# A change to a kernel

A Trainium2 kernel in raw Bass. Each change is traced through the code before it is run; then its result is given, and at the end why.

## The inputs

From the reference program:

~~~python
kernel_name = 'mk_seq_postln_d1_jaxref_r8_4b2c8f'
~~~

The reference program's inputs, by name, type and shape:

~~~text
L0_attn_hidden: float32 [4, 1024, 128]
L0_attn_norm1_w: float32 [128]
L0_attn_norm2_w: float32 [128]
L0_attn_g_wq: float32 [128, 128]
L0_attn_g_kv_down: float32 [128, 32]
L0_attn_g_k_up: float32 [32, 32]
L0_attn_g_v_up: float32 [32, 32]
L0_attn_g_wo: float32 [128, 128]
L0_attn_l_wq: float32 [128, 128]
L0_attn_l_wk: float32 [128, 32]
L0_attn_l_wv: float32 [128, 32]
L0_attn_l_wo: float32 [128, 128]
L0_ffn_sg_w: float32 [256, 128]
L0_ffn_su_w: float32 [256, 128]
L0_ffn_sd_w: float32 [128, 256]
L0_ffn_router_w: float32 [8, 128]
L0_ffn_routing_bias: float32 [8]
L0_ffn_wg: float32 [8, 256, 128]
L0_ffn_wu: float32 [8, 256, 128]
L0_ffn_wd: float32 [8, 128, 256]
~~~

## The kernel

This version passes the check below. Parts that the changes do not touch are left out, as marked.

~~~python
import math
from contextlib import ExitStack
import concourse.bass as bass
from concourse import mybir
F32 = mybir.dt.float32
U32 = mybir.dt.uint32
F16 = mybir.dt.float16
ALU = mybir.AluOpType
ACT = mybir.ActivationFunctionType
AX = mybir.AxisListType
P = 128
D = 128
HEADS = 16
GROUPS = 4
HD = 8
REP = HEADS // GROUPS
# ... lines 17 to 19 left out
TILES = B * TPB
WINDOW = 32
CT = 4
CN = CT * P
CHUNKS = TILES // CT
# ... lines 25 to 27 left out
VW = 32
EXPERTS = 8
# ... lines 30 to 36 left out
LN_EPS = 1e-05
BANK = 512
def nth(steps, name):
    return steps.index(name) + 1
LAYERS = 2
SLOT_COLS = 2 * BANK
RING_SLOTS = 2
PROB_SLOTS = 6
# ... lines 45 to 57 left out
LAST_LOCALS = 4
OUTSIDE = -61440.0
OUTSIDE_GAIN = 2.0 ** 15
POST = 3
LAST_POST = 2
# ... lines 63 to 67 left out
SHARE_TILES = tuple(CT * n for n in SHARE_CHUNKS)
TILES_SO_FAR = tuple(sum(SHARE_TILES[:n + 1]) for n in range(SHARES))
SHARE_FIRST = (0,) + TILES_SO_FAR[:-1]
POSITIONS = 2 * TILES + EXPERTS
SHARE_ENDS = tuple(2 * tiles - EXPERTS for tiles in TILES_SO_FAR[:-1]) + (POSITIONS,)
SHARE_BEGINS = (0,) + SHARE_ENDS[:-1]
SHARE_POSITIONS = tuple(end - begin for begin, end in zip(SHARE_BEGINS, SHARE_ENDS))
# ... lines 75 to 78 left out
LISTS = tuple(EXPERTS * (part + 1) for part in range(SHARES))
# ... lines 80 to 83 left out
ENDS = 16
# ... lines 85 to 107 left out
FIRST_STEP = -29
# ... lines 109 to 142 left out
FILL_PAIRS = [c * CT // 2 + pair for c in FILLED for pair in range(CT // 2)]
# ... lines 144 to 152 left out
class Steps:
    def __init__(self, engine, steps, semaphore, value):
        self.engine, self.steps, self.semaphore, self.value = engine, steps, semaphore, value
    def __call__(self, name, instruction, *operands):
        before = self.value(nth(self.steps, name) - 1)
        if not isinstance(before, int) or before:
            self.engine.wait_ge(self.semaphore, before)
        instruction(*operands).then_inc(self.semaphore, 1)
# ... lines 161 to 175 left out
def choose(dve, st, v, part, p_dve, ranked, stage):
    step = Steps(dve, P_DVE[part], p_dve, lambda n: n)
    tiles, positions, begin, entries = SHARE_TILES[part], SHARE_POSITIONS[part], SHARE_BEGINS[part], LISTS[part]
# ... lines 179 to 182 left out
    prob, is_, place, pick1, others, pick2, picks, slot = (
        v[n][:, 0:tiles, :] for n in ("prob", "is_", "place", "pick1", "others", "pick2", "picks", "slot"))
    top1, first, top2, total, slot1, slot2 = (
# ... lines 186 to 188 left out
    index, marked, table, base = st["index"], st["marked"], st["table"], v["base"]
# ... lines 190 to 207 left out
        step("first1", dve.tensor_reduce, first, place, AX.X, ALU.max)
# ... lines 209 to 224 left out
        for n, shift in enumerate(SHIFTS[part]):
# ... lines 226 to 254 left out
    if stage == "left":
        last_list = part * EXPERTS
        if part:
            if part == FINAL:
                second = ends[0][:, ENDS + EXPERTS:ENDS + 2 * EXPERTS]
# ... lines 260 to 271 left out
        for n, shift in enumerate(END_SHIFTS[part]):
# ... lines 273 to 286 left out
        step("place", dve.scalar_tensor_tensor, block, block, start[:, 0:1], st["numbers"][:, 0:positions], ALU.add, ALU.add)
        step("row", dve.tensor_scalar, st["row_table"][:, of_stage], block, float(P), None, ALU.mult)
        step("owners", dve.tensor_tensor, owners, per_entry(block, EXPERTS), per_position(st["regions"], EXPERTS), ALU.is_ge)
    if stage == "experts":
# ... lines 291 to 293 left out
        if part < FINAL:
# ... lines 295 to 297 left out
            step("newly", dve.tensor_tensor, newly, clipped[:, 1:entries + 1], clipped[:, 0:entries], ALU.subtract)
# ... lines 299 to 302 left out
    if stage == "weights":
        step("total", dve.tensor_tensor, total, top1, top2, ALU.add)
        step("inverse", dve.reciprocal, total, total)
        step("weight2", dve.tensor_tensor, marked[:, of_part, WEIGHT], top2, total, ALU.mult)
        step("gain", dve.tensor_tensor, top1, top1, top2, ALU.subtract)
        step("weight1", dve.tensor_tensor, marked[:, of_part, GAIN_AT], top1, total, ALU.mult)
def slot_order():
    order, step, local = [], FIRST_STEP, iter((1, b, qt) for b in range(B) for qt in range(TPB))
    banks = {}
    def add_local(bank):
        nonlocal step
        tile = next(local)
        step += PAUSES.get(tile, 0)
        order.append((tile, None, None, step))
        banks[tile] = bank
    for j, (b, qt) in enumerate((b, qt) for b in range(B) for qt in range(TPB)):
        start, inside = step, list(LOCAL_INSIDE.get((b, qt), []))
        banks[0, b, qt] = j % 2
        step += PAUSES.get((0, b, qt), 0)
        for kt in [qt] + list(range(qt)):
# ... lines 323 to 326 left out
            for pair in range(2):
                order.append(((0, b, qt), kt, pair, step))
# ... lines 329 to 335 left out
def attention_layers(nc, st):
# ... lines 337 to 340 left out
    chunk_of = {(layer, b, c + t): (layer, b, c) for layer, b, c in CHUNK_ORDER for t in range(SMALL.get((layer, b, c), CT))}
    halves_before = [sum(-(-SMALL.get(chunk, CT) // 2) for chunk in CHUNK_ORDER[:k]) for k in range(len(CHUNK_ORDER) + 1)]
# ... lines 343 to 345 left out
    for n, (tile, kt, pair, step) in enumerate(order):
        if kt is None:
            weighed_in.append((step + BAND_LAG, 0, n, tile, kt))
        elif pair:
# ... lines 350 to 357 left out
    tiles.sort(key=last_step.get)
    QTILES = len(tiles)
# ... lines 360 to 364 left out
    slots = [(position[tile], kt, pair) for tile, kt, pair, _ in order]
# ... lines 366 to 385 left out
    for q in range(QTILES):
        begin = max(last_weighed[q] + (LAST_POST if q >= QTILES - LAST_LOCALS else POST), added_step[-1] + 1 if q else FIRST_STEP)
        project_at[begin] = q
        added_step.append(begin)
    before = {}
    for q in sorted(range(QTILES), key=first_weighed.get):
        before[q] = next((p for p in sorted(range(QTILES), key=first_weighed.get, reverse=True)
# ... lines 393 to 397 left out
    def size_of(chunk):
        return SMALL.get(chunk, CT)
# ... lines 400 to 402 left out
        return PREPARE_SMALL if chunk in SMALL else PREPARE_FIRST if chunk == (0, 0, CT) else PREPARE_LOCAL if chunk[0] else PREPARE
    def stages_beside(starts, route_starts=()):
# ... lines 405 to 408 left out
        for chunk, start in zip(CHUNK_ORDER, starts):
            for when, *stage in table_of(chunk):
                if stage[0] in ("send_values", "spread_keys") and not chunk[0]:
                    continue
                beside.setdefault(start + when, []).append((chunk, *stage))
        return beside
    def banks_of(starts, route_starts=()):
# ... lines 416 to 419 left out
        for s in sorted(beside):
            for chunk, *stage in beside[s]:
                if stage[0] not in SIDE_MOVES:
                    continue
                bank = free_from.index(min(free_from))
# ... lines 425 to 433 left out
    for layer, b, c in CHUNK_ORDER[len(starts):]:
# ... lines 435 to 437 left out
        start = max(starts[-1] + SPACING + START_DELAYS.get((layer, b, c), 0), ready)
# ... lines 439 to 441 left out
    for chunk, start in zip(CHUNK_ORDER, starts):
# ... lines 443 to 452 left out
    for first, entries in ((starts[-1], FILL), (slot_step[N - LAST_LOCALS], FILL_END)):
        for when, *stage in entries:
            fills.setdefault(first + when, []).append(stage)
    STEPS_ALL = range(math.floor(min(beside)), math.ceil(max(max(beside), max(fills), added_step[-1])) + 1)
    ROPE = ["cosine", "sine_even", "sine_odd", "values"]
    NORM = ["head_sum", "head_mean", "head_square", "head_product", "head_factor", "head_scale", "normed"]
    SUM, SPLITS, PAIRINGS = 6, PARTS, 3
    with ExitStack() as ctx:
        def sb(name, shape, dt=F32):
            return ctx.enter_context(nc.sbuf_tensor(name, shape, dt))
        def ps(name, shape, dt=F32):
            return ctx.enter_context(nc.psum_tensor(name, shape, dt))
        def sem(name):
            return st["sem"](name)
# ... lines 467 to 470 left out
        sums = sb("sums", [P, REP, P // VW, VW])
        on = sb("on", [P, P // VW, REP, HD])
# ... lines 473 to 479 left out
        def scores_at(n, at_col, width):
            first = n % RING_SLOTS * SLOT_COLS + at_col
            return ps_s[:, first:first + width]
        def probs_at(n, at_col, width):
            first = n % PROB_SLOTS * SLOT_COLS + at_col
            return prob[:, first:first + width]
# ... lines 486 to 497 left out
        mean, rstd, spare = (sb(n, [P, CT]) for n in ("mean", "rstd", "spare"))
# ... lines 499 to 505 left out
        choice, half, weights = st["choice"], st["half"], st["weights"]
# ... lines 507 to 509 left out
        fill_gates, fill_silus, fill_ups, fill_hiddens, fill_downs, fill_moves, fill_adds = (
            sem(n) for n in ("fill_gates", "fill_silus", "fill_ups", "fill_hiddens", "fill_downs", "fill_moves", "fill_adds"))
        by_head = pairs[:].rearrange("p t s g i d -> p (t s g) i d")
        scored, exped, shut, banded, weighed = (sem(n) for n in ("scored", "exped", "shut", "banded", "weighed"))
        sums_turned, inverses, heads_ready, heads_turned, y_ready, added = (
            sem(n) for n in ("sums_turned", "inverses", "heads_ready", "heads_turned", "y_ready", "added"))
        squared, summed, logged, inverted = (sem(n) for n in ("squared", "summed", "logged", "inverted"))
        xn_ready, xt_turned, xt_ready, projected, rope, roped_ready = (
            sem(n) for n in ("xn_ready", "xt_turned", "xt_ready", "projected", "rope", "roped_ready"))
        head_squared, head_logged, head_inverted, norm, split, paired, turned, parts_out = (
            sem(n) for n in ("head_squared", "head_logged", "head_inverted", "norm", "split", "paired",
                             "turned", "parts_out"))
        values_out, keys_out = (sem(n) for n in ("values_out", "keys_out"))
        rows_cleared = sem("rows_cleared")
        r_loaded, r_dve, r_powered, r_turned, r_moved, r_logits, route_made = (
            sem(n) for n in ("r_loaded", "r_dve", "r_powered", "r_turned", "r_moved", "r_logits",
                             "route_made"))
        p_dve, p_exped, p_ranked = (st[n] for n in ("p_dve", "p_exped", "p_ranked"))
        R_STEPS = (["sum"] + [f"stats{t}" for t in range(CT)] + [f"moments{t}" for t in range(CT)]
                   + ["var_eps"] + [f"token{t}" for t in range(CT)] + ["logit"])
        TOKEN = f"token{CT - 1}"
        values_zeroed, blocks_zeroed, values_cleared, band_made, cleared = (
            sem(n) for n in ("values_zeroed", "blocks_zeroed", "values_cleared", "band_made", "cleared"))
# ... lines 533 to 535 left out
        def rope_value(k, h, name):
            return (halves_before[k] + h) * len(ROPE) + nth(ROPE, name)
        def norm_value(k, name):
            return k * len(NORM) + nth(NORM, name)
# ... lines 540 to 543 left out
        def turn_value(k, j):
            return turns_before(k) + (TURNS - 1, 0, 1).index(j) + 1
        def route_value(k, name):
            return k * len(R_STEPS) + nth(R_STEPS, name)
# ... lines 548 to 556 left out
        def fill_tokens(n):
            first = FILL_PAIRS[n] * 2 % CT
            return routed_tokens(FILL_PAIRS[n] * 2 // CT)[:, first:first + 2, :]
# ... lines 560 to 582 left out
        def at_every_step(attend, stages):
            for s in STEPS_ALL:
                for part, place in zip(attend, PLACES):
                    part(s)
                    for chunk, name, *where in beside.get(s + place, []):
                        if name in stages:
                            stages[name](chunk, chunk_number[chunk], *where)
                for name, n in fills.get(s, []):
# ... lines 591 to 643 left out
        def _(pool):
# ... lines 645 to 647 left out
            def square(chunk, k):
# ... lines 649 to 656 left out
                pool.tensor_tensor(sq[:, 0:size_of(chunk), :], x[:, tiles_of(chunk), :], x[:, tiles_of(chunk), :], ALU.mult
                                   ).then_inc(squared, 1)
                issued(squared, k + 1)
            def scale(chunk, k):
# ... lines 661 to 663 left out
                pool.tensor_tensor(xn[:, 0:n, :], x[:, tiles_of(chunk), :], rstd[:, 0:n].unsqueeze(2).to_broadcast([P, n, D]),
                                   ALU.mult).then_inc(xn_ready, 1)
                issued(xn_ready, k + 1)
            def add(chunk, k):
                cols = slice(0, size_of(chunk) * QK)
                pool.wait_ge(rope, rope_value(k, last_half(chunk), "sine_odd"))
                after(pool, norm, norm_value(k - 1, "normed"))
                pool.tensor_tensor(roped[:, cols], roped[:, cols], tsin[:, cols], ALU.add).then_inc(roped_ready, 1)
                issued(roped_ready, k + 1)
            def square_heads(chunk, k):
# ... lines 674 to 676 left out
                pool.tensor_tensor(sqh[:, cols], roped[:, cols], roped[:, cols], ALU.mult).then_inc(head_squared, 1)
# ... lines 678 to 718 left out
            def repeat_band():
# ... lines 720 to 728 left out
                pool.tensor_scalar(st["outside"], half_band[:], -OUTSIDE, OUTSIDE, ALU.mult, ALU.add).then_inc(band_made, 1)
                pool.tensor_scalar(st["outside_gain"], ident_half[:], OUTSIDE_GAIN, None, ALU.mult).then_inc(band_made, 1)
# ... lines 731 to 743 left out
            def make_route():
                pool.memset(half[:], -0.5).then_inc(route_made, 1)
# ... lines 746 to 758 left out
            def route_power(chunk, k):
                pool.wait_ge(r_dve, route_value(k, "var_eps"))
                pool.tensor_tensor(r_rstd[:], r_rstd[:], half[:, 0:CT], ALU.pow).then_inc(r_powered, 1)
                issued(r_powered, k + 1)
            def send(chunk, k, i):
# ... lines 764 to 770 left out
                pool.indirect_dma_start(
                    st["x_rows"], bass.IndirectOffsetOnAxis(ap=st["index"][:, t, n:n + 1], axis=0), st["marked"][:, t, :], None
                ).then_inc(st["dispatched"][part], 16)
                sent[part] = 16 * (i + 1)
            def fill_hidden(n):
# ... lines 776 to 780 left out
                pool.tensor_tensor(fill_hidden_to[n % FILL_BUFFERS], fill_up_to[n % FILL_BUFFERS], fill_gated_to[n % FILL_BUFFERS],
                                   ALU.mult).then_inc(fill_hiddens, 1)
# ... lines 783 to 808 left out
        def _(act):
            def invert(chunk, k):
# ... lines 811 to 813 left out
                act.activation(rstd[:, of], mean[:, of], ACT.Ln).then_inc(logged, 1)
                act.wait_ge(logged, k + 1)
                act.activation(rstd[:, of], rstd[:, of], ACT.Exp, scale=-0.5).then_inc(inverted, 1)
# ... lines 817 to 867 left out
        def _(dve):
            def refine(value, of, spare, semaphore, done, gain=1.0):
                steps = [(dve.tensor_tensor, spare, value, value, ALU.mult),
                         (dve.tensor_tensor, spare, spare, of, ALU.mult),
                         (dve.tensor_scalar, spare, spare, -0.5 * gain, 1.5 * gain, ALU.mult, ALU.add),
                         (dve.tensor_tensor, value, value, spare, ALU.mult)]
# ... lines 874 to 877 left out
            def sum_squares(chunk, k):
# ... lines 879 to 882 left out
                dve.tensor_scalar(mean[:, of], mean[:, of], 1.0 / D, RMS_EPS, ALU.mult, ALU.add).then_inc(summed, 1)
                if not k:
                    st["fold"]()
            def refine_tokens(chunk, k):
                dve.wait_ge(inverted, k + 1)
                of = slice(0, size_of(chunk))
                refine(rstd[:, of], mean[:, of], spare[:, of], summed, SUM * k + 2)
            def move_tokens(chunk, k):
# ... lines 891 to 897 left out
                dve.tensor_scalar(xt[:, cols], side_tokens(chunk)[:, cols], st["norm_w"][chunk[0]][:], None, ALU.mult
                                  ).then_inc(xt_ready, 1)
            def rotate(chunk, k, h):
# ... lines 901 to 904 left out
                after(dve, norm, norm_value(k - 1, "normed"))
                n = min(2, size_of(chunk) - 2 * h)
                pq = side_projected(chunk, h)[:, 0:n, 0:QK]
                half = pq.rearrange("p t (h i two) -> p t h i two", i=HD // 2, two=2)
# ... lines 909 to 912 left out
                dve.tensor_tensor(roped[:, cols].rearrange("p (t h d) -> p t h d", t=n, d=HD),
                                  pq.rearrange("p t (h d) -> p t h d", d=HD), cs, ALU.mult).then_inc(rope, 1)
                out = tsin[:, cols].rearrange("p (t h i two) -> p t h i two", t=n, i=HD // 2, two=2)
                sn = sin[:, tile:tile + n, :].rearrange("p t (i two) -> p t i two", two=2)
                for to in range(2):
                    dve.tensor_tensor(out[:, :, :, :, to], half[:, :, :, :, 1 - to],
                                      sn[:, :, :, to].unsqueeze(2).to_broadcast([P, n, QK // HD, HD // 2]),
                                      ALU.mult).then_inc(rope, 1)
# ... lines 921 to 931 left out
            def sum_heads(chunk, k):
# ... lines 933 to 936 left out
                dve.tensor_scalar(hs[:, of], hs[:, of], 1.0 / HD, RMS_EPS, ALU.mult, ALU.add).then_inc(norm, 1)
            def normalise(chunk, k):
# ... lines 939 to 943 left out
                dve.tensor_tensor(heads(sqh[:, cols]), heads(roped[:, cols]),
                                  hi[:, 0:n].unsqueeze(2).to_broadcast([P, n, HD]),
                                  ALU.mult).then_inc(norm, 1)
            def split_heads(chunk, k):
                dve.wait_ge(norm, norm_value(k, "normed"))
# ... lines 949 to 952 left out
                dve.tensor_tensor(by_head[:, of, 1, :], heads(sqh[:, cols]), by_head[:, of, 0, :], ALU.subtract
                                  ).then_inc(split, 1)
            def move_parts(chunk, k, j):
# ... lines 956 to 965 left out
                first, width = (c + 2 * j) * P, min(2, size_of(chunk) - 2 * j) * P
                dve.tensor_copy(qs[b % QUERY_BATCHES][:, :, first:first + width], side_parts(chunk, j)[:, :, 0:width]).then_inc(parts_out, 1)
            def turn_sums(q):
                dve.wait_ge(weighed, tile_weighed[q])
                after(dve, heads_ready, globals_before[q])
                dve.transpose(sums[:].rearrange("p r b v -> p (r b v)"), sums_bank(q).rearrange("p r q -> p (r q)")
                              ).then_inc(sums_turned, 1)
            def heads_of(q):
                dve.wait_ge(sums_turned, q + 1)
                inverse = sums_bank(q)[:, 0, 0:REP * P // VW].rearrange("p (r b) -> p r b", r=REP)
                dve.reciprocal(inverse, sums[:, :, :, HD]).then_inc(inverses, 1)
                dve.wait_ge(inverses, globals_before[q] + 1)
                after(dve, heads_turned, q)
                dve.tensor_tensor(on[:].rearrange("p b r d -> p r b d"), sums[:, :, :, 0:HD],
                                  inverse.unsqueeze(3).to_broadcast([P, REP, P // VW, HD]),
                                  ALU.mult).then_inc(heads_ready, 1)
# ... lines 982 to 984 left out
            def local_heads(q):
# ... lines 986 to 991 left out
                dve.tensor_tensor(ot[q % 2][:], values, local_inverse[q % 2][:], ALU.mult).then_inc(heads_turned, 1)
# ... lines 993 to 997 left out
            def band_of(n):
# ... lines 999 to 1001 left out
                dve.tensor_tensor(probs_at(n, 0, SLOT_COLS), probs_at(n, 0, SLOT_COLS), band[:], ALU.mult
# ... lines 1003 to 1019 left out
            def route_step(k):
                return Steps(dve, R_STEPS, r_dve, lambda n, k=k: k * len(R_STEPS) + n)
# ... lines 1022 to 1027 left out
            def route_stats(chunk, k):
                for t in range(CT):
                    route_step(k)(f"stats{t}", dve.bn_stats, r_stats[:, t, :], x[:, tiles_of(chunk).start + t, :])
            def route_moments(chunk, k):
                for t in range(CT):
                    route_step(k)(f"moments{t}", dve.bn_aggr, r_moments[:, t, :], r_stats[:, t, :])
                route_step(k)("var_eps", dve.tensor_scalar, r_rstd[:], r_moments[:, :, 1], LN_EPS, None, ALU.add)
            def route_token(chunk, k):
                dve.wait_ge(r_powered, k + 1)
                for t in range(CT):
                    of = x[:, tiles_of(chunk).start + t, :]
                    route_step(k)(f"token{t}", dve.tensor_scalar, of, of, r_moments[:, t, 0:1], r_rstd[:, t:t + 1],
                                  ALU.subtract, ALU.mult)
            def route_bias(chunk, k):
# ... lines 1042 to 1045 left out
                first = k * CT - SHARE_FIRST[part]
                route_step(k)("logit", dve.tensor_tensor, choice["logits"][part][:, first:first + CT, :], side_logits(chunk),
# ... lines 1048 to 1063 left out
        def _(pe, experts):
            side_free = [None] * SIDES
            open_tiles, weighed_locals = [], []
            def warm(*place):
                products, bank = WARM.get(place, (0, None))
# ... lines 1069 to 1137 left out
            def score(n):
                warm("score", n)
                q, kt, pair = slots[n]
                layer, b, qt = tiles[q]
                chunk = chunk_of[tiles[q]]
                if qt == chunk[2] and (kt == qt and pair == 0 or kt is None):
# ... lines 1144 to 1149 left out
                if layer:
# ... lines 1151 to 1160 left out
                    for m, (kb, at_query, width, at_col) in enumerate(blocks):
                        first = qt * P + at_query
                        last = pe.matmul(scores_at(n, at_col, REP * width).rearrange("p (r q) -> p r q", r=REP),
                                         kd[b % 2][:, kb, :], qs[b % QUERY_BATCHES][:, :, first:first + width],
# ... lines 1165 to 1167 left out
                for j in range(2):
                    g = 2 * pair + j
# ... lines 1170 to 1257 left out
            def attend_sums(s):
                for w in weigh_at.get(s, []):
# ... lines 1260 to 1264 left out
        st.update(added=added, exped=exped, fill_adds=fill_adds, attended=QTILES, scored=N)
        return streams
PAIRS = POSITIONS // 2
SHARE_PAIRS = tuple(end // 2 for end in SHARE_ENDS)
# ... lines 1269 to 1272 left out
SEQUENCE = [step for m in range(PAIRS + 1) for step in [("shared", j) for j, after in SHARED_AFTER.items() if after == m]
            + [("routed", m)] * (m < PAIRS)]
ROUTED_AT = {m: n for n, (kind, m) in enumerate(SEQUENCE) if kind == "routed"}
SHARED_AT = {j: n for n, (kind, j) in enumerate(SEQUENCE) if kind == "shared"}
EARLY_MARKS = {0: -1, 4: 5, 8: 7}
MARKED_AT = {EARLY_MARKS.get(m, ROUTED_AT[m] + 1): m // GROUP for m in range(0, PAIRS, GROUP)}
LATE_WORK = {0: ['sum', 'stats0'], 1: ['stats1', 'stats2', 'stats3', 'stats4'], 2: ['stats5', 'stats6', 'stats7', 'moments0', 'moments1', 'moments2'], 3: ['moments3', 'moments4', 'moments5', 'moments6', 'moments7', 'var_eps']}
# ... lines 1280 to 1284 left out
FINAL_SENDS = 13
POWER_AT = 0
PICK_AT = {1: {'blocks': 6, 'left': 6, 'ends': 7, 'starts': 7, 'past': 8, 'leaps': 8, 'rows': 8, 'experts': 9}, 2: {'prob': 10, 'first': 11, 'second': 12, 'third': 12, 'weights': 13, 'totals': 14, 'scan': 14, 'slots': 14, 'slot1': 14, 'slot2': 14, 'blocks': 15, 'left': 16, 'ends': 17, 'starts': 20, 'past': 20, 'leaps': 21, 'rows': 21, 'experts': 23}}
TURN_AT = {c: SHARED_AT[c * CT // 2] - 3 for c in range(LATE) if c not in FILLED} | {
    c: LATE_TURNS[c - LATE] for c in range(LATE, CHUNKS)}
# ... lines 1290 to 1307 stand in the diff
    with ExitStack() as ctx:
        def sb(name, shape, dt=F32):
            return ctx.enter_context(nc.sbuf_tensor(name, shape, dt))
        def ps(name, shape, dt=F32):
            return ctx.enter_context(nc.psum_tensor(name, shape, dt))
        def sem(name):
            return st["sem"](name)
# ... lines 1315 to 1325 left out
        acc = sb("acc", [P, TILES, D])
        chosen_y = [sb(f"chosen_y{f}", [P, CT, 2, D]) for f in range(CHUNKS)]
        result = [sb(f"result{p}", [P, CT, D]) for p in range(RESULTS)]
        stats = [sb(f"stats{f}", [P, CT, 6]) for f in range(CHUNKS)]
        moments = [sb(f"moments{f}", [P, CT, 2]) for f in range(CHUNKS)]
        rstd, shift = ([sb(f"{n}{f}", [P, CT]) for f in range(CHUNKS)] for n in ("rstd", "shift"))
# ... lines 1332 to 1338 left out
        x_loaded, l_dve, l_powered, l_tokens, l_logits = (
            sem(n) for n in ("x_loaded", "l_dve", "l_powered", "l_tokens", "l_logits"))
        p_dve, p_exped, p_ranked = (st[n] for n in ("p_dve", "p_exped", "p_ranked"))
        marks_read = sem("marks_read")
        y_sent = [sem(f"y_sent{part}") for part in range(SHARES)]
        rows_turned, rows_moved, tokens_turned, tokens_moved = (
            sem(n) for n in ("rows_turned", "rows_moved", "tokens_turned", "tokens_moved"))
        gates, silus, hiddens, downs, y_out, weights_copied = (
# ... lines 1347 to 1352 stand in the diff
        def after(engine, semaphore, value):
            if value > 0:
                engine.wait_ge(semaphore, value)
        def part_of(m):
            return sum(m >= end for end in SHARE_PAIRS)
        def sent_of(m):
# ... lines 1359 to 1364 stand in the diff
            return ps_gu[n % 2][:, 0]
        def up(n):
            return ps_gu[n % 2][:, 1]
        def turned_at(step):
            return [c for c, when in TURN_AT.items() if when == step]
        TURNED = sorted(TURN_AT, key=TURN_AT.get)
        streams = {}
        @of_engine(streams, "sync")
        def _(sp):
            sp.dma_start(x_in[:], st["hidden_tiles"][:, late, :]).then_inc(x_loaded, 16)
            def load_chosen(part):
# ... lines 1376 to 1382 stand in the diff
                    after(sp, p_dve[part_of(m)], picked(part_of(m), "row"))
                    sp.load(row_at, st["row_table"][0:1, 2 * m:2 * (m + GROUP)])
                    first_rows = [sp.snap(r, min_val=0, max_val=(X_BLOCKS - 1) * P) for r in row_at]
                if m in SHARE_PAIRS:
                    sp.wait_ge(dispatched[part_of(m)], 16 * 2 * SHARE_TILES[part_of(m)])
                after(sp, rows_turned, m - RING + 1)
                after(sp, marks_read, len(MARKS) * ((m - RING) // GROUP + 1))
                for t in range(2):
                    sp.dma_start(rows[:, m % RING, t, :], x_rows[bass.ds(first_rows[2 * (m % GROUP) + t], P), :]
# ... lines 1392 to 1399 stand in the diff
                pool.wait_ge(l_dve, nth(LATE_STEPS, "var_eps"))
                pool.tensor_tensor(l_rstd[:], l_rstd[:], st["half"][:], ALU.pow).then_inc(l_powered, 1)
            def dispatch():
                pool.wait_ge(p_dve[FINAL], picked(FINAL, "index2"))
                pool.wait_ge(l_tokens, LATE_TILES)
                for t in range(SHARE_FIRST[FINAL], TILES):
                    for k in range(2):
                        pool.indirect_dma_start(
                            x_rows, bass.IndirectOffsetOnAxis(ap=index[:, t, k:k + 1], axis=0), st["marked"][:, t, :], None
                        ).then_inc(dispatched[FINAL], 16)
            def send_y(m):
                pool.wait_ge(y_out, ROUTED_AT[m] + 1)
                for t in range(2):
                    pool.indirect_dma_start(
# ... lines 1414 to 1421 stand in the diff
                    pool.indirect_dma_start(
                        x_rows, bass.IndirectOffsetOnAxis(ap=index[:, t, k:k + 1], axis=0), st["marked"][:, t, :], None
                    ).then_inc(dispatched[1], 16)
            dispatch_rest()
            for m in range(PAIRS):
                if m == POWER_AT:
                    late_power()
                if m == FINAL_SENDS:
                    dispatch()
                for f in [f for f in results if POWER_BEFORE.get(f) == m]:
                    power(f)
# ... lines 1433 to 1438 stand in the diff
            copied_at = [[act.alloc_register(f"copied{s}_{k}") for k in range(2 * GROUP)] for s in range(2)]
            weights_at = {}
            def silu(n):
                act.wait_ge(gates, n + 1)
# ... lines 1443 to 1449 left out
            def move_tokens(c):
                act.wait_ge(tokens_turned, TURNED.index(c) + 1)
                act.activation(tokens_t[:, chunk(c), :], ps_x[:], ACT.Copy).then_inc(tokens_moved, 1)
            def copy_weights(m):
# ... lines 1454 to 1460 left out
                if m >= 2:
                    act.wait_ge(gates, ROUTED_AT[m - 2] + 1)
                for t, e in enumerate(weights_at[m]):
                    act.activation(expert_weights[m % 2][:, t, :], weights[:, bass.ds(e, 2 * FF)], ACT.Copy
# ... lines 1465 to 1476 stand in the diff
                                   scale=rstd[f][:, t:t + 1]).then_inc(f_result, 1)
            def late_tokens(begin, end):
                act.wait_ge(l_dve, nth(LATE_STEPS, "shift"))
                for t in range(begin, end):
# ... lines 1481 to 1485 left out
            for step in STEPS:
# ... lines 1487 to 1492 left out
                    late_tokens(*LATE_TOKENS[step])
                for c in turned_at(step):
                    move_tokens(c)
                if step == LATE_EXP_AT:
# ... lines 1497 to 1503 stand in the diff
            def late_step():
                return Steps(dve, LATE_STEPS, l_dve, lambda n: n)
            def late_step_of(name):
                step = late_step()
# ... lines 1508 to 1510 left out
                elif name == "var_eps":
                    step(name, dve.tensor_scalar, l_rstd[:], l_moments[:, :, 1], LN_EPS, None, ALU.add)
                else:
                    t = int(name[-1])
                    if name.startswith("stats"):
                        step(name, dve.bn_stats, l_stats[:, t, :], x[:, LATE * CT + t, :])
# ... lines 1517 to 1525 stand in the diff
                    step(f"moments{t}", dve.bn_aggr, moments[f][:, t, :], stats[f][:, t, :])
            def multiply(n):
                dve.wait_ge(silus, n + 1)
                after(dve, downs, n - 1)
                to = hidden_t[n % 2][:].rearrange("p f t n -> p (f t n)")
                dve.tensor_tensor(to, up(n), gated[n % 2][:], ALU.mult).then_inc(hiddens, 1)
            def move_y(n):
                dve.wait_ge(downs, n + 1)
                kind, m = SEQUENCE[n]
                if kind == "routed":
                    dve.wait_ge(marks_read, len(MARKS) * (m // GROUP + 1))
                    dve.tensor_tensor(y[m][:], ps_y[n % 2][:], of_weight[:, m, :].unsqueeze(2).to_broadcast([P, 2, D]), ALU.mult
                                      ).then_inc(y_out, 1)
                    return
                pair = slice(2 * m, 2 * m + 2)
                dve.tensor_tensor(acc[:, pair, :], x[:, pair, :], ps_y[n % 2][:], ALU.add).then_inc(y_out, 1)
            def read_marks(g):
                pairs = slice(g * GROUP, (g + 1) * GROUP)
                step = Steps(dve, MARKS, marks_read, lambda n: g * len(MARKS) + n)
# ... lines 1545 to 1549 left out
                of = rows[:, g * GROUP % RING:g * GROUP % RING + GROUP, :, :]
                step("is_first", dve.tensor_tensor, is_first[:], of[:, :, :, FIRST_EXPERT],
                     choice["expert"][:, 2 * g * GROUP:2 * (g + 1) * GROUP].rearrange("p (m t) -> p m t", t=2), ALU.is_equal)
                step("to_row", dve.scalar_tensor_tensor, to_row[:, pairs, :], is_first[:], -1.0, of[:, :, :, TO_ROW], ALU.mult,
# ... lines 1554 to 1564 stand in the diff
            for n in (-1, *STEPS):
                if 0 <= n < len(SEQUENCE):
                    multiply(n)
                if n in MARKED_AT:
                    read_marks(MARKED_AT[n])
                if 0 <= n - LAST < len(SEQUENCE):
# ... lines 1571 to 1576 stand in the diff
                    late_step_of(name)
                if n == LATE_SHIFT:
                    dve.wait_ge(l_powered, 1)
                    late_step()("shift", dve.scalar_tensor_tensor, l_shift[:], l_moments[:, :, 0], -1.0, l_rstd[:], ALU.mult, ALU.mult)
                if n == LOGITS_AT:
# ... lines 1582 to 1588 left out
                        dve.wait_ge(p_ranked[part], 1)
                    choose(dve, st, choice, part, p_dve[part], [ps_r[:, 1 + k] for k in range(2)], stage)
                for f in [f for f, when in GATHERED_AT.items() if when == n]:
                    combine(f, n)
                for f in results:
# ... lines 1594 to 1601 stand in the diff
            weights_at, side_moved = {}, {}
            def side_free():
                for semaphore, value in side_moved.values():
                    pe.wait_ge(semaphore, value)
            def load_weights(m):
# ... lines 1607 to 1612 left out
            def gate_up(n):
# ... lines 1614 to 1617 left out
                else:
                    pe.wait_ge(tokens_moved, TURNED.index(2 * m // CT) + 1)
# ... lines 1620 to 1636 left out
            def turn_tokens(c):
                side_free()
                side_moved["tokens"] = (tokens_moved, TURNED.index(c) + 1)
# ... lines 1640 to 1642 left out
            def down(n):
                kind, m = SEQUENCE[n]
                pe.wait_ge(hiddens, n + 1)
                after(pe, y_out, n - 1)
# ... lines 1647 to 1660 left out
            for n in STEPS:
# ... lines 1662 to 1669 left out
                for part in [part for part, at in PICK_AT.items() if at.get("weights", -2) + 1 == n]:
# ... lines 1671 to 1674 left out
                if n == LOGITS_AT:
                    pe.wait_ge(tokens_moved, TURNED.index(CHUNKS - 1) + 1)
# ... lines 1677 to 1687 left out
def setup_phase(nc, ins, st):
    with ExitStack() as ctx:
        down_t, up = st["down_t"], st["up"]
        ps_w = ctx.enter_context(nc.psum_tensor("ps_w", [P, 2 * KV], F32))
        latent_loaded, made = (st["sem"](n) for n in ("latent_loaded", "made"))
        folded = st["folded"]
        streams = {}
        first = [
# ... lines 1696 to 1701 left out
        second = [
# ... lines 1703 to 1709 left out
        def _(sp):
# ... lines 1711 to 1714 left out
            for to, of in second:
                sp.dma_start(to, of).then_inc(st["local_loaded"], 16)
        @of_engine(streams, "scalar")
        def _(act):
            for n, (to, of) in enumerate(first):
# ... lines 1720 to 1748 left out
def program(nc, ins, out):
    with ExitStack() as ctx:
        def sb(name, shape, dt=F32):
            return ctx.enter_context(nc.sbuf_tensor(name, shape, dt))
        st = {
            "sem": lambda name: ctx.enter_context(nc.semaphore(name)),
# ... lines 1755 to 1767 left out
        st.update(down_t=folding[0:32, 0:D], up=folding[0:32, D:D + 2 * KV], outside_gain=folding[:, 0:P // 2].bitcast(F16),
                  outside=folding[:, P // 2:P // 2 + KEYS].bitcast(F16), folded=ctx.enter_context(nc.semaphore("folded")))
        st.update(
            weights=sb("weights", [P, (1 + EXPERTS) * WEIGHTS]),
            constants=sb("constants", [P, CONSTANTS]),
            **{n: [ctx.enter_context(nc.semaphore(f"{n}{part}")) for part in range(SHARES)] for n in ("p_dve", "p_exped", "p_ranked")},
            expert_ins=ins, global_loaded=ctx.enter_context(nc.semaphore("global_loaded")),
            x_second=ctx.enter_context(nc.semaphore("x_second")), local_loaded=ctx.enter_context(nc.semaphore("local_loaded")), x_loaded=[ctx.enter_context(nc.semaphore(f"x_in_batch{b}")) for b in range(B)],
            choice=choice_tiles(sb), half=sb("half", [P, SHARE_TILES[FINAL]]),
            x=st["marked"][:, :, 0:D], ids=sb("ids", [P, TILES]), index=sb("index", [P, TILES, 2], U32),
# ... lines 1778 to 1787 left out
        st.update(rank=views["rank"], numbers=views["numbers"], regions=views["regions"], first_slots=views["first_slots"],
                  origins=[views["origins"], views["origins_twice"], views["origins_thrice"]],
                  multiples=views["multiples"].rearrange("p (e m) -> p e m", e=EXPERTS))
        st.update(rows=sb("rows", [P, RING, 2, ROW]),
                  rows_loaded=[ctx.enter_context(nc.semaphore(f"rows_loaded{p}")) for p in range(RING)])
# ... lines 1793 to 1839 left out
def kernel(**inputs):
# ... lines 1841 to 1878 left out
    return run_bass_kernel_spmd(nc, [arrays], core_ids=[0]).results[0]["out"]
~~~

## The check

Each version is built for the chip and then run in the instruction-level simulator with its race detector on. The run must end, and the outputs must be finite and agree with the reference within bounds. A version can fail by a data race, a semaphore race, a deadlock, NaN or inf, wrong values, a read of memory that it has not written, or a refusal by the build. The simulator fills memory that was never written with NaN and refuses most reads of bytes that still belong to an earlier tile.

## Change 1, to the kernel above

~~~diff
--- before.py
+++ after.py
@@ -1290,18 +1290,24 @@
 GATHERED_AT = {0: 35, 1: 36, 3: 38, 2: 39, 4: 41, 5: 43, 6: 47, 7: 49}
 LAST = 1
 AHEAD = 2
-END_AT = {0: (36, 36), 1: (37, 37), 3: (39, 40), 2: (40, 41), 4: (42, 44), 5: (44, 44), 6: (48, 48), 7: (50, 50)}
+END_AT = {0: (36, 36), 1: (37, 37), 3: (39, 40), 2: (40, 41), 4: (42, 44), 5: (44, 44), 6: (48, 48), 7: (49, 50)}
 SHIFT_AT = {0: 39, 1: 40, 3: 43, 2: 43, 4: 45, 5: 45, 6: 50, 7: 51}
 POWER_BEFORE = {0: 28, 1: 30, 3: 32, 2: 33}
 RESULTS = 4
+CLOSING = CHUNKS - 1
+HALVED = CHUNKS - 2
 STEPS = range(0, len(SEQUENCE) + 7)
 def expert_phase(nc, ins, out, st):
     x, ident, weights, choice = (st[k] for k in ("x", "ident", "weights", "choice"))
     index, table, x_rows, dispatched = (st[k] for k in ("index", "table", "x_rows", "dispatched"))
     late = slice(LATE * CT, CHUNKS * CT)
     MARKS = ["is_first", "to_row", "gain", "weight"]
-    END = (["first", "second"] + [f"{name}{t}" for pair in range(CT // 2) for name in ("stats", "moments")
-                                  for t in range(2 * pair, 2 * pair + 2)] + ["var_eps", "shift"])
+    def end_names(f):
+        sums = {CLOSING: [], HALVED: ["first0", "second0", "first1", "second1"]}.get(f, ["first", "second"])
+        return sums + [f"{name}{t}" for pair in range(CT // 2) for name in ("stats", "moments")
+                       for t in range(2 * pair, 2 * pair + 2)] + (["shift"] if f != CLOSING else [])
+    END = [end_names(f) for f in range(CHUNKS)]
+    LAST_MOMENTS = f"moments{CT - 1}"
     LATE_TILES = (CHUNKS - LATE) * CT
     LATE_STEPS = (["sum"] + [f"stats{t}" for t in range(LATE_TILES)] + [f"moments{t}" for t in range(LATE_TILES)]
                   + ["var_eps", "shift", "logit"])
@@ -1347,6 +1353,7 @@
             sem(n) for n in ("gates", "silus", "hiddens", "downs", "y_out", "weights_copied"))
         chosen = [sem(f"chosen{f}") for f in range(CHUNKS)]
         f_dve = [sem(f"f_dve{f}") for f in range(CHUNKS)]
+        closing_sums, halved = sem("closing_sums"), sem("halved")
         f_rstd, f_result, out_stored = sem("f_rstd"), sem("f_result"), [sem(f"out_stored{p}") for p in range(RESULTS)]
         results = sorted(SHIFT_AT, key=SHIFT_AT.get)
         powers = results
@@ -1359,6 +1366,10 @@
             return sum(m >= end for end in SENT_PAIRS)
         def chunk(c):
             return slice(c * CT, (c + 1) * CT)
+        def store(queue, f, begin, end):
+            place = results.index(f) % RESULTS
+            queue.dma_start(out.rearrange("b (t p) d -> p (b t) d", p=P)[:, f * CT + begin:f * CT + end, :],
+                            result[place][:, begin:end, :]).then_inc(out_stored[place], 16)
         def routed(n):
             return SEQUENCE[n][0] == "routed"
         def gate(n):
@@ -1376,7 +1387,11 @@
                 sp.wait_ge(y_sent[part], 16 * 2 * sum(sent_of(m) == part for m in range(PAIRS)))
                 for f in [f for f in GATHERED_AT if SHARE_FIRST[part] <= f * CT < TILES_SO_FAR[part]]:
                     of = y_rows[2 * f * CN:2 * (f + 1) * CN, :].rearrange("(t p k) d -> p t k d", p=P, k=2)
-                    sp.dma_start(chosen_y[f][:], of).then_inc(chosen[f], 16)
+                    if f == HALVED:
+                        sp.dma_start(chosen_y[f][:, 0:2], of[:, 0:2]).then_inc(chosen[f], 16)
+                        sp.dma_start(chosen_y[f][:, 2:CT], of[:, 2:CT]).then_inc(halved, 16)
+                    else:
+                        sp.dma_start(chosen_y[f][:], of).then_inc(chosen[f], 16)
             row_at = [sp.alloc_register(f"row{k}") for k in range(2 * GROUP)]
             for m in range(RING, PAIRS):
                 if m % GROUP == 0:
@@ -1392,8 +1407,10 @@
                                  ).then_inc(rows_loaded[m % RING], 16)
             for part in range(SHARES):
                 load_chosen(part)
+            sp.wait_ge(f_result, CT * CHUNKS)
+            store(sp, CLOSING, 2, CT)
             for p in range(RESULTS):
-                sp.wait_ge(out_stored[p], 16 * CHUNKS // RESULTS)
+                sp.wait_ge(out_stored[p], 16 * (CHUNKS // RESULTS + (p == results.index(CLOSING) % RESULTS)))
         @of_engine(streams, "gpsimd")
         def _(pool):
             def late_power():
@@ -1414,8 +1431,15 @@
                         y_rows, bass.IndirectOffsetOnAxis(ap=to_row[:, m, t:t + 1], axis=0), y[m][:, t, :], None
                     ).then_inc(y_sent[sent_of(m)], 16)
             def power(f):
-                pool.wait_ge(f_dve[f], nth(END, "var_eps"))
-                pool.tensor_tensor(rstd[f][:], rstd[f][:], st["half"][:, 0:CT], ALU.pow).then_inc(f_rstd, 1)
+                pool.wait_ge(f_dve[f], nth(END[f], LAST_MOMENTS))
+                pool.scalar_tensor_tensor(rstd[f][:], moments[f][:, :, 1], LN_EPS, st["half"][:, 0:CT], ALU.add, ALU.pow).then_inc(f_rstd, 1)
+            def sum_closing():
+                of = acc[:, chunk(CLOSING), :]
+                pool.wait_ge(chosen[CLOSING], 16)
+                pool.wait_ge(y_out, SHARED_AT[2 * CLOSING + 1] + 1)
+                pool.tensor_tensor(of, of, chosen_y[CLOSING][:, :, 0, :], ALU.add).then_inc(closing_sums, 1)
+                pool.wait_ge(closing_sums, 1)
+                pool.tensor_tensor(of, of, chosen_y[CLOSING][:, :, 1, :], ALU.add).then_inc(closing_sums, 1)
             def dispatch_rest():
                 for i in range(SENT_INSIDE, 2 * SHARE_TILES[1]):
                     t, k = SHARE_FIRST[1] + i // 2, i % 2
@@ -1433,6 +1457,8 @@
                 send_y(m)
             for f in results:
                 if f not in POWER_BEFORE:
+                    if f == HALVED:
+                        sum_closing()
                     power(f)
         @of_engine(streams, "scalar")
         def _(act):
@@ -1465,12 +1491,11 @@
                                    ).then_inc(weights_copied, 1)
             def store_result(f):
                 place = results.index(f)
-                act.wait_ge(f_result, CT * (place + 1))
-                act.dma_start(out.rearrange("b (t p) d -> p (b t) d", p=P)[:, chunk(f), :], result[place % RESULTS][:]
-                              ).then_inc(out_stored[place % RESULTS], 16)
+                act.wait_ge(f_result, CT * (place + 1) if f != CLOSING else CT * place + 2)
+                store(act, f, 0, CT if f != CLOSING else 2)
             def normed(f):
                 place = results.index(f)
-                act.wait_ge(f_dve[f], nth(END, "shift"))
+                act.wait_ge(f_dve[f], nth(END[f], "shift"))
                 after(act, out_stored[place % RESULTS], 16 * (place // RESULTS))
                 for t in range(CT):
                     act.activation(result[place % RESULTS][:, t, :], acc[:, f * CT + t, :], ACT.Identity, bias=shift[f][:, t:t + 1],
@@ -1497,7 +1522,8 @@
                     act.wait_ge(l_dve, nth(LATE_STEPS, "logit"))
                     act.activation(choice["logits"][FINAL][:], choice["logits"][FINAL][:], ACT.Exp, scale=-1.0).then_inc(p_exped[FINAL], 1)
                 for f in [f for f in results if SHIFT_AT[f] + 1 == step]:
-                    normed(f)
+                    if f != CLOSING:
+                        normed(f)
                     store_result(f)
         @of_engine(streams, "vector")
         def _(dve):
@@ -1517,9 +1543,11 @@
                     else:
                         step(name, dve.bn_aggr, l_moments[:, t, :], l_stats[:, t, :])
             def end_step(f):
-                return Steps(dve, END, f_dve[f], lambda n: n)
+                return Steps(dve, END[f], f_dve[f], lambda n: n)
             def end_pair(f, pair):
                 step = end_step(f)
+                if f == CLOSING and not pair:
+                    dve.wait_ge(closing_sums, 2)
                 for t in range(2 * pair, 2 * pair + 2):
                     step(f"stats{t}", dve.bn_stats, stats[f][:, t, :], acc[:, f * CT + t, :])
                 for t in range(2 * pair, 2 * pair + 2):
@@ -1554,11 +1582,27 @@
                      ALU.add)
                 step("gain", dve.tensor_tensor, is_first[:], is_first[:], of[:, :, :, GAIN_AT], ALU.mult)
                 step("weight", dve.tensor_tensor, of_weight[:, pairs, :], is_first[:], of[:, :, :, WEIGHT], ALU.add)
+            def close(f):
+                place = results.index(f)
+                dve.wait_ge(out_stored[place % RESULTS], 16 * (place // RESULTS))
+                for t in range(CT):
+                    dve.tensor_scalar(result[place % RESULTS][:, t, :], acc[:, f * CT + t, :], moments[f][:, t, 0:1], rstd[f][:, t:t + 1],
+                                      ALU.subtract, ALU.mult).then_inc(f_result, 1)
             def combine(f, n):
+                if f == CLOSING:
+                    return
                 step = end_step(f)
                 dve.wait_ge(chosen[f], 16)
                 if f not in FILLED:
                     dve.wait_ge(y_out, SHARED_AT[2 * f + 1] + 1)
+                if f == HALVED:
+                    for part in range(2):
+                        if part:
+                            dve.wait_ge(halved, 16)
+                        of, of_chosen = acc[:, f * CT + 2 * part:f * CT + 2 * part + 2, :], chosen_y[f][:, 2 * part:2 * part + 2]
+                        step(f"first{part}", dve.tensor_tensor, of, of, of_chosen[:, :, 0, :], ALU.add)
+                        step(f"second{part}", dve.tensor_tensor, of, of, of_chosen[:, :, 1, :], ALU.add)
+                    return
                 step("first", dve.tensor_tensor, acc[:, chunk(f), :], (x if f in FILLED else acc)[:, chunk(f), :],
                      chosen_y[f][:, :, 0, :], ALU.add)
                 step("second", dve.tensor_tensor, acc[:, chunk(f), :], acc[:, chunk(f), :], chosen_y[f][:, :, 1, :], ALU.add)
@@ -1571,6 +1615,9 @@
                     move_y(n - LAST)
                 for f in [f for f in results if SHIFT_AT[f] == n]:
                     dve.wait_ge(f_rstd, powers.index(f) + 1)
+                    if f == CLOSING:
+                        close(f)
+                        continue
                     end_step(f)("shift", dve.scalar_tensor_tensor, shift[f][:], moments[f][:, :, 0], -1.0, rstd[f][:], ALU.mult,
                                 ALU.mult)
                 for name in LATE_WORK.get(n, []):
@@ -1594,8 +1641,6 @@
                     for pair in range(CT // 2):
                         if END_AT[f][pair] == n:
                             end_pair(f, pair)
-                    if END_AT[f][1] == n:
-                        end_step(f)("var_eps", dve.tensor_scalar, rstd[f][:], moments[f][:, :, 1], LN_EPS, None, ALU.add)
         @of_engine(streams, "tensor")
         def _(pe):
             ahead = [[pe.alloc_register(f"ahead{s}_{k}") for k in range(2 * GROUP)] for s in range(2)]
~~~

### Trace

1. The hunks in order.
   - Constants: `END_AT[7]` goes from (50, 50) to (49, 50). New are `CLOSING` = CHUNKS-1, `HALVED` = CHUNKS-2 and per-chunk `END` lists without `var_eps`.
   - Semaphores `closing_sums` and `halved` are added.
   - `store` is a helper that writes `out` from `result[place]` on a given queue.
   - `load_chosen` splits the load of `chosen_y[6]` over `chosen[6]` and `halved`.
   - sync: a wait on `f_result` at `CT * CHUNKS`, a half store of the closing chunk, and new final counts on `out_stored`.
   - gpsimd: `power` becomes `scalar_tensor_tensor` from `moments` to `rstd`. `sum_closing` adds into `acc`.
   - scalar: `store_result` takes new wait values, and `normed` is skipped for the closing chunk.
   - vector: `end_pair` waits `closing_sums`. `close` writes `result` and increments `f_result`. `combine` skips 7 and halves 6. `var_eps` is removed.

2. Numbers. `GATHERED_AT` has keys 0 to 7, so CHUNKS = 8 and CT = 4; `CLOSING` = 7 and `HALVED` = 6. `results` is sorted stably by `SHIFT_AT`, giving [0, 1, 3, 2, 4, 5, 6, 7]. Chunk 6 has place 6 and result buffer 2. Chunk 7 has place 7 and result buffer 3, whose earlier user is chunk 2 at place 3.

3. Do the `END` counts match? An ordinary chunk has first, second, stats0, stats1, moments0, moments1, stats2, stats3, moments2, moments3, shift: `moments3` is 10 and `shift` 11. Chunk 6 has four sums, so `moments3` is 12 and `shift` 13. Chunk 7 has no sums, so `stats0` is 1 and `moments3` 8. `Steps` waits for the number before each name, and names are issued in list order: `combine` at 47, `end_pair` at 48 and shift at 50 for chunk 6; 49 and 50 for chunk 7. The counts agree.

4. Is the new `power` sound? It reads `moments[f][:, :, 1]`, adds `LN_EPS` and raises to `half`, all [P, 4] in SBUF, so the ban on GpSimd touching PSUM does not apply. It waits for `moments3`, and the vector engine writes `rstd` nowhere now. The same add then pow was formerly two instructions. The vector engine uses the same operand order of `scalar_tensor_tensor` elsewhere; the Trainium skill does not say whether gpsimd takes this instruction with pow, which leaves a small doubt.

5. Does `sum_closing` read finished data? It waits `chosen[7]` at 16 and `y_out` at `SHARED_AT[15] + 1`, which are the waits that `combine(7)` had. `LATE_WORK` names stats0 to stats7, so eight tiles are late and LATE = 6; chunk 7 is not in `FILLED`, and the key 15 is the one `combine` used. The second add waits `closing_sums` 1, and `end_pair(7, 0)` waits 2 before reading `acc`. This access is ordered.

6. Can pool and vector wait on each other? Pool issues power(4), power(5), `sum_closing`, power(6), power(7). `sum_closing` needs only the load and `move_y`, both of which precede vector step 49. Vector step 50 waits `f_rstd` 7, from power(6), needing `f_dve[6]` 12 of step 48. Step 51 waits `f_rstd` 8, from power(7), needing `f_dve[7]` 8 of step 50. No cycle is found. Sync issues all its loads before its wait on `f_result`, so the loads are not held either.

7. Is the halved load covered? First half: `chosen[6]` at 16 for tiles 0 and 1. Second half: `halved` at 16, waited before tiles 2 and 3. Each semaphore has one DMA, as the DMA page of the Trainium skill asks of in-flight transfers. The halves are disjoint, and this closes.

8. `out_stored[3]`: chunk 2 adds 16, then the two closing halves add 16 each, 48 in all. Sync waits `16 * (2 + 1)` = 48; the other buffers wait 32. `close` waits 16 before overwriting buffer 3; the later increments need `f_result` from `close` first. The full sum is unambiguous even with two stores in flight.

9. Who increments `f_result`? `normed(f)` on scalar adds 4 for each of places 0 to 6, total 28. `close(7)` on vector adds 4:
   `ALU.subtract, ALU.mult).then_inc(f_result, 1)`.
   Scalar waits `CT * (place + 1)`, so for chunk 6 it waits 28, and for the closing chunk `CT * place + 2` = 30. Must scalar's 25th to 28th increments precede those of `close`?

10. The waits ahead of `close` are `f_rstd` at 8 and `out_stored[3]` at 16. The first comes from pool's power(7), which depends on `f_dve[7]`, a vector count. The second is the store of chunk 2, after `f_result` 16 only. Neither mentions the scalar activations of chunk 6. Vector's shift(6) at step 50 releases `normed(6)`, but vector never waits for its result.

11. Hand run. Scalar is at 24 when shift(6) completes. `normed(6)` first waits `out_stored[2]` at 16, then issues four activations. Meanwhile vector runs stats2, stats3, moments2, moments3 of chunk 7, pool runs power(7), and vector begins `close`. If two activations and two `close` writes have finished, `f_result` is 24 + 2 + 2 = 28. `act.wait_ge(f_result, 28)` passes, and `store(act, 6, 0, 4)` may read tiles 2 and 3 of `result[2]` before they are written.

12. Does scalar's own program order save it? The wait exists because issue on the engine is not completion, and the DMA runs apart from the ACTIVATE pipeline. So no. The wait at 30 has the same defect: 28 from scalar plus 2, or 26 plus 4. In the second case `close` itself is complete, so the bytes of that store are good, yet the count is still met by different increments. Sync's wait at 32 needs every increment and closes.

13. Forecast: the certain defect on every schedule is the missing order between two engines' increments of `f_result` against the waits of 28 and 30. A race detector should name this as a semaphore race, with the unordered read of `result[2]` as its data side. The pool instruction's legality is the remaining smaller doubt. No deadlock or count fault was found.

Verdict before the run: it fails with a semaphore race (chance of passing: 9 in 100).

### Result

The version was refused by the build.

~~~text
ValueError: I-1828: Engine Pool is invalid for TensorScalarPtr instruction. Must be DVE. A scalar_tensor_tensor runs only on the Vector engine (DVE), and the compiler refuses the program. Use nc.vector.scalar_tensor_tensor
  line 1856, in program: @block.gpsimd
  line 1860, in _: experts["gpsimd"](pool)
  line 1456, in _: power(f)
  line 1435, in power: pool.scalar_tensor_tensor(rstd[f][:], moments[f][:, :, 1], LN_EPS, st["half"][:, 0:CT], ALU.add, ALU.pow).then_inc(f_rstd, 1)
~~~

## Trying a fix

The message refuses `pool.scalar_tensor_tensor` in `power`: the instruction runs only on the Vector engine. The change set this off by folding the old `var_eps` add and the pow into one gpsimd instruction. Step 4 held this only as a doubt. A repair needs forms that gpsimd already uses: `tensor_scalar` for the add, then `tensor_tensor` for the pow, with a wait between them. This keeps the work off vector. `f_rstd` can count both, so vector waits for `2 * (powers.index(f) + 1)`. No other printed gpsimd line makes the refused call. The refusal also hides the fault of steps 9 to 12: `close` and `normed` both raise `f_result`. Counting the writes of `close` on `f_dve[7]`, after its 8 named steps, separates them without another semaphore.

~~~diff
--- before.py
+++ after.py
@@ -1408,5 +1408,5 @@
             for part in range(SHARES):
                 load_chosen(part)
-            sp.wait_ge(f_result, CT * CHUNKS)
+            sp.wait_ge(f_dve[CLOSING], nth(END[CLOSING], LAST_MOMENTS) + CT)
             store(sp, CLOSING, 2, CT)
             for p in range(RESULTS):
@@ -1433,5 +1433,7 @@
             def power(f):
                 pool.wait_ge(f_dve[f], nth(END[f], LAST_MOMENTS))
-                pool.scalar_tensor_tensor(rstd[f][:], moments[f][:, :, 1], LN_EPS, st["half"][:, 0:CT], ALU.add, ALU.pow).then_inc(f_rstd, 1)
+                pool.tensor_scalar(rstd[f][:], moments[f][:, :, 1], LN_EPS, None, ALU.add).then_inc(f_rstd, 1)
+                pool.wait_ge(f_rstd, 2 * powers.index(f) + 1)
+                pool.tensor_tensor(rstd[f][:], rstd[f][:], st["half"][:, 0:CT], ALU.pow).then_inc(f_rstd, 1)
             def sum_closing():
                 of = acc[:, chunk(CLOSING), :]
@@ -1492,5 +1494,8 @@
             def store_result(f):
                 place = results.index(f)
-                act.wait_ge(f_result, CT * (place + 1) if f != CLOSING else CT * place + 2)
+                if f == CLOSING:
+                    act.wait_ge(f_dve[f], nth(END[f], LAST_MOMENTS) + 2)
+                else:
+                    act.wait_ge(f_result, CT * (place + 1))
                 store(act, f, 0, CT if f != CLOSING else 2)
             def normed(f):
@@ -1588,5 +1593,5 @@
                 for t in range(CT):
                     dve.tensor_scalar(result[place % RESULTS][:, t, :], acc[:, f * CT + t, :], moments[f][:, t, 0:1], rstd[f][:, t:t + 1],
-                                      ALU.subtract, ALU.mult).then_inc(f_result, 1)
+                                      ALU.subtract, ALU.mult).then_inc(f_dve[f], 1)
             def combine(f, n):
                 if f == CLOSING:
@@ -1615,5 +1620,5 @@
                     move_y(n - LAST)
                 for f in [f for f in results if SHIFT_AT[f] == n]:
-                    dve.wait_ge(f_rstd, powers.index(f) + 1)
+                    dve.wait_ge(f_rstd, 2 * (powers.index(f) + 1))
                     if f == CLOSING:
                         close(f)
~~~

Both gpsimd forms already occur in the kernel, and the wait between them orders the reread of `rstd`. Powers run in the order of `results`, so vector waits 2, 4, up to 16. `f_result` now rises only on scalar and ends at 28. `f_dve[7]` reaches 8, then 12; its waits are 8, 10 and 12, all raised by vector. The remaining risk is a use of these counts in a left-out line, or a fault in the split load or closing sums. Chance of passing: 84 in 100.

The patched version passed the check.

The run confirms that the build takes the split `power` and that the whole patch passes the check; it was not run on a chip. It cures the refusal, at the cost of the fused instruction; the add could instead return to vector. The move to `f_dve[7]` was not tested alone. "its waits are 8, 10 and 12" is false: `Steps` on vector also waits for 1 to 7.

## Why change 1 failed

The engine alone decides the refusal; operands, shapes and waits play no part. The rule comes from the message. Before the change each instruction was on an engine that took it: `var_eps` was a `tensor_scalar` on vector, and the pow a `tensor_tensor` on pool.

For the second fault the rule is that an increment which a wait did not count must be ordered after that wait or after the increments it counted.

On a chip. The build refuses this version, so no program exists and nothing reaches a chip.

The trace in hindsight. Step 4 went wrong. It named the right instruction on the right engine but left only "a small doubt", and step 13 ranked that below the semaphore, without weighing that a build refusal comes before any race. The verdict was right that the version fails and wrong about how: the race detector never ran. The printed code gave a warning: the pool's printed compute calls were `tensor_tensor`, `tensor_scalar` and `memset`, while each `scalar_tensor_tensor` before the change was on `dve`, and the old code split the add and the pow over two engines. No printed line states the engine rule itself; the message does.

Steps 9 to 12 found a second fault that holds by the code. The patched version does not have it: `f_result` is raised by scalar alone, and the writes of `close` are counted on `f_dve[7]`. No run had the shared `f_result` without the refused call, so a report of it by the checker is likely but not shown.

To carry over. When a change puts an instruction on an engine that did not run it before, by fusing two or by moving one, check that the build takes it on that engine: `scalar_tensor_tensor` builds only on the Vector engine. A build refusal is met before any race.
